# A change to a kernel

A Trainium2 kernel in raw Bass. Each change is traced through the code before it is run; then its result is given, and at the end why.

## The inputs

From the reference program:

~~~python
kernel_name = 'mk_seq_postln_d1_jaxref_r4_d7de12'
~~~

The reference program's inputs, by name, type and shape:

~~~text
L0_attn_x: float32 [1, 2048, 1024]
L0_attn_Wqkv: float32 [1024, 768]
L0_attn_bqkv: float32 [768]
L0_attn_Wo: float32 [256, 1024]
L0_attn_bo: float32 [1024]
L0_ffn_gate_qweight: int32 [128, 2752]
L0_ffn_gate_scales: float32 [8, 2752]
L0_ffn_gate_qzeros: int32 [8, 344]
L0_ffn_gate_g_idx: int32 [1024]
L0_ffn_up_qweight: int32 [128, 2752]
L0_ffn_up_scales: float32 [8, 2752]
L0_ffn_up_qzeros: int32 [8, 344]
L0_ffn_up_g_idx: int32 [1024]
L0_ffn_down_qweight: int32 [344, 1024]
L0_ffn_down_scales: float32 [21, 1024]
L0_ffn_down_qzeros: int32 [21, 128]
L0_ffn_down_g_idx: int32 [2752]
~~~

## The kernel

This version passes the check below. Parts that the changes do not touch are left out, as marked.

~~~python
import numpy as np
import concourse.bass as bass
from concourse import mybir
from concourse.alu_op_type import AluOpType as ALU
ACT = mybir.ActivationFunctionType
F32 = mybir.dt.float32
F32R = mybir.dt.float32r
BF16 = mybir.dt.bfloat16
I32 = mybir.dt.int32
AX_X = mybir.AxisListType.X
P = 128
BANK = 512
TOKENS, HID, HEAD, INTER = 2048, 1024, 256, 2752
PACK, BITS = 8, 4
EPS = 1e-5
CHUNK = 512
CHUNKS = TOKENS // CHUNK
TT = CHUNK // P
KT = HID // P
HT = HEAD // P
NKEY = TOKENS // P
KB = TOKENS // BANK
NH = HID // BANK
HALF = TOKENS // 2
HALVES = TOKENS // HALF
HC = HALF // BANK
HTT = HALF // P
PAIR = 2 * P
PAIRS = -(-INTER // PAIR)
INTER_PAD = PAIRS * PAIR
GROUPS_IN = HID // 128
GROUPS_DOWN = INTER // 128
BLOCKS = PAIRS + 1
ROW_IN = PAIR + PAIR // 2
ROW_DOWN = HID + HID // 2
QUAD = 4
UNIT = QUAD * PAIR
assert UNIT == HID and QUAD * ROW_IN == ROW_DOWN
SBUF_FIRST = 16512
class Map:
    def __init__(self, nc, at):
        self.nc, self.at = nc, at
    def put(self, name, shape, dtype):
        t = self.nc.alloc_sbuf_tensor_at(name, shape, dtype, offset=self.at)
        self.at += -(-int(np.prod(shape[1:])) * (2 if dtype == BF16 else 4) // 32) * 32
        assert self.at <= self.nc.sbuf_usable_end, (name, self.at)
        return t
class Steps:
    def __init__(self, eng, sem, value):
        self.eng, self.sem, self.value = eng, sem, value
    def mark(self, ins):
        ins.then_inc(self.sem, 1)
        self.value = self.value + 1
    def wait(self):
        self.eng.wait_ge(self.sem, self.value)
def wait_apart(eng, keep, sem, value):
    value = value if isinstance(value, int) else eng.to_reg(value)
    eng.wait_ge(keep["const"], 3)
    eng.wait_ge(sem, value)
def three_pass(pe, out, lhs, rhs, first, last):
    pe.matmul(out, lhs[0], rhs[0], start=first, stop=False)
    pe.matmul(out, lhs[0], rhs[1], start=False, stop=False)
    return pe.matmul(out, lhs[1], rhs[0], start=False, stop=last)
def phase_qkv(nc, d, ps, keep, sem):
    m = Map(nc, keep["end"])
# ... lines 66 to 68 left out
    x_f32 = m.put("a_x_f32", [P, KT, CHUNK], F32)
    x_hi = m.put("a_x_hi", [P, KT, CHUNK], F32R)
    x_lo = m.put("a_x_lo", [P, KT, CHUNK], F32R)
    q_hl = m.put("a_q_hl", [P, 2, HT, CHUNK], F32R)
    v_f32 = m.put("a_v_f32", [P, TT, HEAD], F32)
# ... lines 74 to 84 left out
    zbf["up"] = m.put("a_zbf_up", [P, INTER_PAD], BF16)
    assert m.at <= keep["end"] + 4 * KT * 3 * HEAD
    tab_in, tab_out, z_done = sem("a_tab_in"), sem("a_tab_out"), sem("a_z_done")
    k_hi, k_lo, v_hi, v_lo = keep["k_hi"], keep["k_lo"], keep["v_hi"], keep["v_lo"]
# ... lines 89 to 91 left out
    q_out = sem("a_q_out")
    whi_done, wlo_done = sem("a_whi_done"), sem("a_wlo_done")
    xhi_done, xlo_done = sem("a_xhi_done"), sem("a_xlo_done")
    x_used = sem("a_x_used")
    qk_ready, v_ready = sem("a_qk_ready"), sem("a_v_ready")
# ... lines 97 to 104 left out
    def unpack_zeros(dve, step):
        for n, (name, groups) in enumerate((("gate", GROUPS_IN), ("up", GROUPS_IN), ("down", GROUPS_DOWN))):
            words = zp[name].shape[1]
            if n:
                dve.wait_ge(z_done, n)
            for j in range(PACK):
                ins = dve.tensor_scalar(znib[0:groups, 0:words, j], zp[name][0:groups, :], BITS * j, 15,
                                        ALU.logical_shift_right, ALU.bitwise_and)
            step.mark(ins)
            step.wait()
            dve.tensor_scalar(zbf[name][0:groups, :], znib[0:groups, 0:words, :].rearrange("g w j -> g (w j)"),
                              1.0, None, ALU.add).then_inc(z_done, 1)
    def form_rows(dve, step):
        for name, groups, stride in (("gate", GROUPS_IN, BLOCKS), ("up", GROUPS_IN, BLOCKS), ("down", GROUPS_DOWN, 1)):
            g, out = g_idx[name], keep["row_" + name]
            a, b = gi_a[:, 0:g.shape[1]], gi_b[:, 0:g.shape[1]]
            for make in (lambda: dve.tensor_copy(a, g[:, :]),
                         lambda: dve.tensor_scalar(b, a, 0.0, float(groups), ALU.is_lt, ALU.mult),
                         lambda: dve.tensor_tensor(b, a, b, ALU.add),
                         lambda: dve.tensor_scalar(a, b, 0.0, float(groups - 1), ALU.max, ALU.min),
                         lambda: dve.tensor_scalar(out, a, float(stride), None, ALU.mult)):
                step.mark(make())
                step.wait()
    with nc.Block() as block:
        @block.sync
        def _(sp):
# ... lines 131 to 135 left out
            def chunk(c, fetch):
                if fetch:
                    for k in range(KT):
                        sp.wait_ge(xlo_done, KT * c + k + 1)
                        sp.dma_start(x_f32[:, k, :], x_src[k][:, bass.ts(c + 1, CHUNK)]).then_inc(x_in[k], 16)
                sp.wait_ge(qklo_done, 4 * c + 4 + 2)
                sp.dma_start(q_dst[c], q_hl[:, :, :, :].rearrange("p s h t -> p (s h t)").bitcast(F32)
                             ).then_inc(q_out, 16)
# ... lines 144 to 152 left out
        def _(pool):
# ... lines 154 to 156 left out
            for name in ("gate", "up"):
                tab = d["table_" + name].rearrange("(g b) w -> g b w", b=BLOCKS)
                src = d["scales_" + name].rearrange("g (b n) -> g b n", n=PAIR)
                pool.dma_start(tab[:, 0:PAIRS, 0:PAIR], src).then_inc(tab_out, 16)
                pool.dma_start(tab[:, PAIRS:BLOCKS, 0:PAIR], src[:, 0:1, :]).then_inc(tab_out, 16)
            pool.dma_start(d["table_down"][:, 0:HID], d["scales_down"]).then_inc(tab_out, 16)
            pool.memset(keep["ident"][:, :], 0.0).then_inc(keep["const"], 1)
# ... lines 164 to 167 left out
            for n, name in enumerate(("gate", "up")):
                pool.wait_ge(z_done, n + 1)
                tab = d["table_" + name].rearrange("(g b) w -> g b w", b=BLOCKS)
                src = zbf[name][0:GROUPS_IN, :].bitcast(F32).rearrange("g (b n) -> g b n", n=PAIR // 2)
                pool.dma_start(tab[:, 0:PAIRS, PAIR:ROW_IN], src).then_inc(tab_out, 16)
                pool.dma_start(tab[:, PAIRS:BLOCKS, PAIR:ROW_IN], src[:, 0:1, :]).then_inc(tab_out, 16)
            pool.wait_ge(z_done, 3)
            pool.dma_start(d["table_down"][:, HID:ROW_DOWN], zbf["down"][0:GROUPS_DOWN, 0:HID].bitcast(F32)
# ... lines 176 to 178 left out
        def _(act):
            for k in range(KT):
                act.wait_ge(w_in[k], 16)
                act.activation(w_hi[:, k, :], w_f32[:, k, :], ACT.Copy).then_inc(whi_done, 1)
                act.wait_ge(x_in[k], 16)
                act.activation(x_hi[:, k, :], x_f32[:, k, :], ACT.Copy).then_inc(xhi_done, 1)
            act.wait_ge(bias_in, 32)
            def chunk(c, fetch):
# ... lines 187 to 194 left out
                if fetch:
                    for k in range(KT):
# ... lines 197 to 199 left out
                        else:
                            act.wait_ge(v_ready, TT * c + TT)
                        act.activation(x_hi[:, k, :], x_f32[:, k, :], ACT.Copy).then_inc(xhi_done, 1)
                for t in range(TT):
                    act.wait_ge(v_done, TT * c + TT + t + 1)
                    act.activation(v_hi[:, bass.ds(c * TT + t, 1), :].rearrange("p a h -> p (a h)"),
                                   v_f32[:, t, :], ACT.Copy).then_inc(vhi_done, 1)
            act.sem_inc(q_out, 16)
            with act.Fori(0, CHUNKS - 1) as c:
# ... lines 209 to 211 left out
        def _(dve):
            dve.sem_inc(qklo_done, 4)
            dve.sem_inc(v_done, TT)
            for k in range(KT):
                dve.wait_ge(whi_done, k + 1)
                dve.tensor_tensor(w_lo[:, k, :], w_f32[:, k, :], w_hi[:, k, :].bitcast(F32), ALU.subtract
                                  ).then_inc(wlo_done, 1)
                dve.wait_ge(xhi_done, k + 1)
                dve.tensor_tensor(x_lo[:, k, :], x_f32[:, k, :], x_hi[:, k, :].bitcast(F32), ALU.subtract
                                  ).then_inc(xlo_done, 1)
            dve.wait_ge(tab_in, 16 * 6)
            dve.wait_ge(wlo_done, KT)
            step = Steps(dve, sem("a_step"), 0)
            unpack_zeros(dve, step)
            form_rows(dve, step)
            dve.wait_ge(bias_in, 32)
            def chunk(c, fetch):
                for f in range(4):
# ... lines 230 to 234 left out
                    dve.scalar_tensor_tensor(out=lo, in0=ps[:, f, :], scalar=bias_col[:, f:f + 1], in1=hi.bitcast(F32),
                                             op0=ALU.add, op1=ALU.subtract).then_inc(qklo_done, 1)
                if fetch:
                    for k in range(KT):
                        dve.wait_ge(xhi_done, KT * (c + 1) + k + 1)
                        dve.tensor_tensor(x_lo[:, k, :], x_f32[:, k, :], x_hi[:, k, :].bitcast(F32), ALU.subtract
                                          ).then_inc(xlo_done, 1)
                for t in range(TT):
                    dve.wait_ge(v_ready, TT * c + t + 1)
# ... lines 244 to 256 left out
        def _(pe):
            with pe.Fori(0, CHUNKS) as c:
                for k in range(KT):
                    pe.wait_ge(wlo_done, k + 1)
                    pe.wait_ge(xlo_done, KT * c + k + 1)
                    for f in range(4):
                        if k == 0:
# ... lines 264 to 267 left out
                        if k == KT - 1:
                            mm.then_inc(qk_ready, 1)
                for k in range(KT):
                    for t in range(TT):
# ... lines 272 to 276 left out
                        if k == KT - 1 and t < TT - 1:
                            mm.then_inc(v_ready, 1)
                    mm.then_inc(x_used if k < KT - 1 else v_ready, 1)
def layer_norm_steps(dve, keep, x, stats, mv, step, var_done):
    for h in range(NH):
        ins = dve.bn_stats(stats[:, h, :], x[:, h * BANK:(h + 1) * BANK])
    step.mark(ins)
    wait_apart(dve, keep, step.sem, step.value)
    dve.bn_aggr(mv, stats[:, :, :].rearrange("p h s -> p (h s)")).then_inc(var_done, 1)
def phase_attention(nc, d, ps, keep, sem, feed):
# ... lines 287 to 291 left out
    RING = 4
# ... lines 293 to 317 left out
    with nc.Block() as block:
# ... lines 319 to 329 left out
            def chunk(c):
                for t in range(TT):
                    sp.wait_ge(x1_out[t], 16 * c + 16)
                    sp.dma_start(x[:, t, :], x_tiles[c * TT + t]).then_inc(x_in[t], 16)
                for t in range(TT):
                    sp.wait_ge(x1_done, TT * c + t + 1)
                    sp.dma_start(x1_tiles[c * TT + t], x[:, t, :]).then_inc(x1_out[t], 16)
# ... lines 337 to 342 left out
        def _(pool):
            rows = Steps(pool, feed.row_step, 0)
            feed.first_rows(pool, rows)
            rows.wait()
            for u in (GA, GB):
                feed.gather(pool, u)
# ... lines 349 to 360 left out
        def _(act):
            act.wait_ge(wo_in, 32)
            for h in range(HT):
                act.activation(wo_hi[:, h, :], wo_f32[:, h, :], ACT.Copy).then_inc(wohi_done, 1)
            def chunk(c, fetch):
                for t in range(TT):
# ... lines 367 to 375 left out
                for k in range(NKEY):
                    act.wait_ge(pt_ready, NKEY * c + k + 1)
                    if k >= RING:
                        act.wait_ge(pv_done, (NKEY - 1) * c + k - RING + 1)
                    act.activation(pt_hi[:, k % RING, :], ps[:, k % 2, :], ACT.Copy).then_inc(pthi_done, 1)
                for h in range(HT):
                    act.wait_ge(o_ready, c + 1)
                    act.activation(o_hi[:, h, :], ps[:, 2 + h, :], ACT.Copy).then_inc(ohi_done, 1)
            with act.Fori(0, CHUNKS - 1) as c:
                chunk(c, True)
            chunk(CHUNKS - 1, False)
        @block.vector
        def _(dve):
# ... lines 389 to 393 left out
            def low(c, k):
                dve.wait_ge(pthi_done, NKEY * c + k + 1)
                dve.tensor_tensor(pt_lo[:, k % RING, :], ps[:, k % 2, :], pt_hi[:, k % RING, :].bitcast(F32),
                                  ALU.subtract).then_inc(ptlo_done, 1)
            def add(j, t):
                dve.wait_ge(proj_ready, TT * j + t + 1)
                dve.wait_ge(bo_added, TT * j + t + 1)
                dve.scalar_tensor_tensor(out=x[:, t, :], in0=ps[:, NH * t:NH * t + NH, :].rearrange("p b n -> p (b n)"),
                                         scalar=row_inv[:, t:t + 1], in1=x[:, t, :], op0=ALU.mult, op1=ALU.add
                                         ).then_inc(proj_added, 1)
            def statistics(j, t, step):
                dve.wait_ge(proj_added, TT * j + TT + t + 1)
                layer_norm_steps(dve, keep, x[:, t, :], stats, mv[:, t, :], step, var_done)
            def normalise(j, t):
                dve.wait_ge(rstd_done, TT * j + t + 1)
                dve.tensor_scalar(x[:, t, :], x[:, t, :], mv[:, t, 0:1], rstd[:, t:t + 1], ALU.subtract, ALU.mult
                                  ).then_inc(x1_done, 1)
# ... lines 411 to 446 left out
            FIRST, STEPS = TT + 1, 2 * TT + 1
# ... lines 448 to 460 left out
        def _(pe):
            def project(j, t):
                for n in range(NH):
                    for h in range(HT):
                        lhs = [o[:, h, t * P:(t + 1) * P] for o in (o_hi, o_lo)]
                        rhs = [w[:, h, n * BANK:(n + 1) * BANK] for w in (wo_hi, wo_lo)]
                        mm = three_pass(pe, ps[:, NH * t + n, :], lhs, rhs, h == 0, h == HT - 1)
                mm.then_inc(proj_ready, 1)
            def chunk(c):
                first = isinstance(c, int)
# ... lines 471 to 474 left out
                for t in range(TT):
# ... lines 476 to 479 left out
                    for b in range(KB):
                        for h in range(HT):
                            lhs = [q_hl[:, s, h, t * P:(t + 1) * P] for s in range(2)]
                            rhs = [k[:, h, b * BANK:(b + 1) * BANK] for k in (k_hi, k_lo)]
                            mm = three_pass(pe, ps[:, KB * (t % 2) + b, :], lhs, rhs, h == 0, h == HT - 1)
                    mm.then_inc(scores_ready, 1)
                if not first:
                    for t in range(TT):
                        pe.wait_ge(exp_done, TT * c + 3 + t // 2)
                        project(c - 1, t)
                def turn(k):
                    if k == 0:
                        pe.wait_ge(exp_done, TT * c + TT)
                        if not first:
                            pe.wait_ge(proj_added, TT * c + 2)
                    if k >= 2:
                        pe.wait_ge(ptlo_done, NKEY * c + k - 1)
                    for t in range(TT):
                        tr = pe.transpose(ps[:, k % 2, t * P:(t + 1) * P], prob[:, t, k * P:(k + 1) * P],
                                          keep["ident"][:, :])
                    tr.then_inc(pt_ready, 1)
                turn(0)
                turn(1)
                for k in range(NKEY):
                    pe.wait_ge(ptlo_done, NKEY * c + k + 1)
                    for h in range(HT):
                        lhs = [v[:, k, h * P:(h + 1) * P] for v in (v_hi, v_lo)]
                        rhs = [pt[:, k % RING, :] for pt in (pt_hi, pt_lo)]
                        mm = three_pass(pe, ps[:, 2 + h, :], lhs, rhs, k == 0, k == NKEY - 1)
                    mm.then_inc(pv_done if k < NKEY - 1 else o_ready, 1)
                    if k + 2 < NKEY:
                        turn(k + 2)
# ... lines 512 to 521 left out
DN0, DN1, GA, GB, UA, UB = range(6)
UNITS = 6
GATES = {GA: (0, 0), GB: (0, 1), UA: (1, 0), UB: (1, 1)}
SZ_SLOT = (1, 2, 0, 1, 2, 0)
SZ_FIRST, SZ_PAIR = (128, 64, 64), (128, 80, 80)
SZ_WITH = (16, 16, 64, 80, 80, 128)
PRO = 4
def unit(g, u):
    return g * UNITS + (PRO + u)
class Feed:
    def __init__(self, nc, d, keep, sem):
# ... lines 533 to 540 left out
        self.wt = m.put("f_wt", [P, 2, UNIT], F32)
        self.q_in = m.put("f_q_in", [P, 2, PAIR], I32)
        self.q_dn = m.put("f_q_dn", [P, 2, HID], I32)
        self.silu = m.put("f_silu", [P, 2 * HC, BANK], F32)
        self.x_ring = self.silu[:, :, :].rearrange("p (s n) t -> p s (n t)", s=2)
        self.cur_in = m.put("f_cur_in", [P, 2, KT], I32)
        self.cur_dn = m.put("f_cur_dn", [P, 2], I32)
# ... lines 548 to 554 left out
        self.row_step, self.unit_step = sem("f_row_step"), sem("f_unit_step")
        self.w_made, self.wlo_done = sem("f_w_made"), sem("f_wlo_done")
        self.qdn_src = d["q_down"].rearrange("(t r) n -> t r n", r=P // PACK)
        self.x1_tiles = d["x1_scratch"].rearrange("(h n p) c -> h n p c", h=HALVES, p=P)
    def load_in(self, sp, w, blk):
        sp.dma_start(self.q_in[:, w, :], self.d[("q_gate", "q_up")[w]][blk]).then_inc(self.qin_in[w], 16)
    def load_dn(self, sp, t, blk):
        src = self.qdn_src[2 * blk + t].unsqueeze(1).to_broadcast([P // PACK, PACK, HID])
        sp.dma_start(self.q_dn[:, t, :], src).then_inc(self.qdn_in[t], 16)
    def load_ring(self, sp, h, t):
        sp.dma_start(self.x_ring[:, t % 2, :], self.x1_tiles[h, t]).then_inc(self.ring_in[t % 2], 16)
    def first_rows(self, pool, step):
        for w, name in enumerate(("gate", "up")):
            ins = pool.tensor_copy(self.cur_in[:, w, :], self.keep["row_" + name])
        step.mark(ins)
    def gather(self, pool, u):
        slot = SZ_SLOT[u]
        if u in GATES:
            w, quad = GATES[u]
            table, width = self.d[("table_gate", "table_up")[w]], ROW_IN
            rows = [self.cur_in[:, w, k:k + 1] for k in range(QUAD * quad, QUAD * quad + QUAD)]
        else:
            table, width, rows = self.d["table_down"], ROW_DOWN, [self.cur_dn[:, u:u + 1]]
        for i, row in enumerate(rows):
            pool.indirect_dma_start(out=self.sz[slot][:, i * width:(i + 1) * width], out_offset=None, in_=table,
                                    in_offset=bass.IndirectOffsetOnAxis(ap=row, axis=0)).then_inc(self.sz_in[slot], 16)
    def unpack(self, dve, g, u):
        n, slot, s = unit(g, u), u % 2, SZ_SLOT[u]
        step = Steps(dve, self.unit_step, n * 2)
        val, sz = self.wt[:, slot, :], self.sz[s]
        if not (isinstance(n, int) and n < 2):
            dve.wait_ge(self.wlo_done, n - 1)
        if u in GATES:
            w, quad = GATES[u]
            dve.wait_ge(self.qin_in[w], (g + 1) * 16 + 16)
            for i in range(QUAD):
                ins = dve.tensor_scalar(val.bitcast(I32)[:, i * PAIR:(i + 1) * PAIR], self.q_in[:, w, :],
                                        BITS * (QUAD * quad + i), 15, ALU.logical_shift_right, ALU.bitwise_and)
            ints = val.bitcast(I32).rearrange("p (i n) -> p i n", i=QUAD)
            val = val.rearrange("p (i n) -> p i n", i=QUAD)
            scale = sz.rearrange("p (i w) -> p i w", i=QUAD)[:, :, 0:PAIR]
            zero = sz.bitcast(BF16).rearrange("p (i w) -> p i w", i=QUAD)[:, :, 2 * PAIR:3 * PAIR]
        else:
            dve.wait_ge(self.qdn_in[u], g * 16 + 16)
            ins = dve.tensor_scalar(val.bitcast(I32), self.q_dn[:, u, :], self.shift[:, 0:1], 15,
                                    ALU.logical_shift_right, ALU.bitwise_and)
            ints, scale, zero = val.bitcast(I32), sz[:, 0:HID], sz.bitcast(BF16)[:, 2 * HID:3 * HID]
        step.mark(ins)
        step.wait()
        dve.wait_ge(self.sz_in[s], g * SZ_PAIR[s] + (SZ_FIRST[s] + SZ_WITH[u]))
        step.mark(dve.tensor_tensor(val, ints, zero, ALU.subtract))
        step.wait()
        dve.tensor_tensor(val, val, scale, ALU.mult).then_inc(self.w_made, 1)
def phase_mlp(nc, d, ps, keep, sem, feed):
    m = Map(nc, keep["end_const"])
    x_hi, x_lo = m.put("c_x_hi", [P, KT, HALF], F32R), m.put("c_x_lo", [P, KT, HALF], F32R)
    acc = m.put("c_acc", [P, HTT, HID], F32)
    in_hi, in_lo = m.put("c_in_hi", [P, 2, KT, PAIR], F32R), m.put("c_in_lo", [P, 2, KT, PAIR], F32R)
    dn_hi, dn_lo = m.put("c_dn_hi", [P, 2, HID], F32R), m.put("c_dn_lo", [P, 2, HID], F32R)
    h_hi, h_lo = m.put("c_h_hi", [P, 2, HALF], F32R), m.put("c_h_lo", [P, 2, HALF], F32R)
    stats = m.put("c_stats", [P, HTT, NH, 6], F32)
    mv, var_eps, rstd = m.put("c_mv", [P, HTT, 2], F32), m.put("c_var_eps", [P, HTT], F32), m.put("c_rstd", [P, HTT], F32)
    neg_mean = m.put("c_neg_mean", [P, HTT], F32)
    assert m.at <= feed.start
    silu, x_ring, wt = feed.silu, feed.x_ring, feed.wt
    spare = [t.rearrange("p (s k) n -> p s (k n)", s=2).bitcast(F32) for t in (in_hi[:, 1, :, :], in_lo[:, 1, :, :])]
    x0_tiles = [t[:, s, :] for t in (x_ring, *spare, dn_hi[:, :, :].bitcast(F32)) for s in range(2)]
    x0_in = [sem(f"c_x0_in{t}") for t in range(HTT)]
    ring_in, sz_in, row_step, unit_step, w_made, wlo_done = (
        feed.ring_in, feed.sz_in, feed.row_step, feed.unit_step, feed.w_made, feed.wlo_done)
    acc_in = [sem(f"c_acc_in{t}") for t in range(HTT)]
    out_done = [sem(f"c_out_done{t}") for t in range(HTT)]
    ln_step, eps_step, whi_done = sem("c_ln_step"), sem("c_eps_step"), sem("c_whi_done")
    xt_ready, xhi_done, xlo_done = sem("c_xt_ready"), sem("c_xhi_done"), sem("c_xlo_done")
    gate_ready, up_ready = sem("c_gate_ready"), sem("c_up_ready")
    down_ready = sem("c_down_ready")
    silu_done, h_made, hhi_done, hlo_done = sem("c_silu_done"), sem("c_h_made"), sem("c_hhi_done"), sem("c_hlo_done")
    acc_done = sem("c_acc_done")
    var_done, rstd_done, x2_done = sem("c_var_done"), sem("c_rstd_done"), sem("c_x2_done")
    BLK = 2 * HC
    DN = HTT * NH
    XT = HTT * 2
    assert BLK == 4 and DN == 16
    x1_tiles = d["x1_scratch"].rearrange("(h n p) c -> h n p c", h=HALVES, p=P)
    out_tiles = d["out"].rearrange("(h n p) c -> h n p c", h=HALVES, p=P)
    def halves(eng, body):
        for h in range(HALVES):
            with eng.Fori(0, PAIRS - 1) as p:
                body(h, p, p + h * PAIRS, False)
            body(h, PAIRS - 1, h * PAIRS + PAIRS - 1, True)
            yield h
    def more(h, last):
        return not (last and h == HALVES - 1)
    with nc.Block() as block:
        @block.sync
        def _(sp):
            def body(h, p, g, last):
                if more(h, last):
                    for t in range(2):
                        sp.wait_ge(unit_step, unit(g, DN0 + t) * 2 + 1)
                        feed.load_dn(sp, t, p + 1)
                    sp.wait_ge(unit_step, unit(g, GB) * 2 + 1)
                    feed.load_in(sp, 0, p + 2)
                    if last:
                        sp.wait_ge(hlo_done, g * BLK + 2 * BLK)
                        for t in range(HTT):
                            if t >= 2:
                                sp.wait_ge(xt_ready, XT * (h + 1) + 2 * (t - 2) + 2)
                            feed.load_ring(sp, h + 1, t)
                    sp.wait_ge(unit_step, unit(g, UB) * 2 + 1)
                    feed.load_in(sp, 1, p + 2)
            for t in range(2, HTT):
                sp.dma_start(x0_tiles[t], x1_tiles[0, t]).then_inc(x0_in[t], 16)
# ... lines 668 to 684 left out
        def _(pool):
            def body(h, p, g, last):
                def fetch(u):
                    wait_apart(pool, keep, w_made, unit(g, u) - 2)
                    feed.gather(pool, u)
                step = Steps(pool, row_step, g * 2 + (h + 1))
                for s in (1, 2):
                    pool.wait_ge(sz_in[s], g * SZ_PAIR[s] + SZ_FIRST[s])
                step.mark(pool.tensor_copy(feed.cur_dn[:, :], keep["row_down"][:, bass.ts(p, 2)]))
                step.wait()
                fetch(DN0)
                fetch(DN1)
                wait_apart(pool, keep, sz_in[0], g * SZ_PAIR[0] + SZ_FIRST[0])
                step.mark(pool.tensor_scalar(feed.cur_in[:, :, :], feed.cur_in[:, :, :], 1.0, None, ALU.add))
                step.wait()
                if more(h, last):
                    for u in (GA, GB, UA, UB):
                        fetch(u)
# ... lines 703 to 705 left out
            for h in halves(pool, body):
# ... lines 707 to 711 left out
                for t in range(HTT):
                    pool.wait_ge(var_done, HTT * h + t + 1)
                    step.mark(pool.tensor_scalar(var_eps[:, t:t + 1], mv[:, t, 1:2], EPS, None, ALU.add))
                    step.mark(pool.tensor_scalar(neg_mean[:, t:t + 1], mv[:, t, 0:1], -1.0, None, ALU.mult))
                    step.wait()
                    step.mark(pool.tensor_tensor(out=rstd[:, t:t + 1], in0=var_eps[:, t:t + 1],
                                                 in1=keep["minus_half"][:, 0:1], op=ALU.pow))
                    step.wait()
                    pool.tensor_tensor(out=neg_mean[:, t:t + 1], in0=neg_mean[:, t:t + 1], in1=rstd[:, t:t + 1],
                                       op=ALU.mult).then_inc(rstd_done, 1)
        @block.scalar
        def _(act):
            def in_hi_unit(n, w, half):
                out = in_hi[:, w, QUAD * half:QUAD * (half + 1), :].rearrange("p i n -> p (i n)")
                act.wait_ge(w_made, n + 1)
                act.activation(out, wt[:, half, :], ACT.Copy).then_inc(whi_done, 1)
            def x_hi_quad(h, k, bank):
                act.wait_ge(xt_ready, XT * h + k + 1)
                t, quad = k // 2, k % 2
                act.activation(x_hi[:, QUAD * quad:QUAD * (quad + 1), t * P:(t + 1) * P],
                               ps[:, bank, :].rearrange("p (i t) -> p i t", t=P), ACT.Copy).then_inc(xhi_done, 1)
            def body(h, p, g, last):
                for b in range(BLK):
                    act.wait_ge(gate_ready, g * BLK + b + 1)
                    act.wait_ge(hlo_done, g * BLK + b + 1)
                    act.activation(silu[:, b, :], ps[:, b, :], ACT.Silu).then_inc(silu_done, 1)
                    if b < 2:
                        act.wait_ge(w_made, unit(g, DN0 + b) + 1)
                        act.wait_ge(down_ready, g * DN + DN)
                        act.activation(dn_hi[:, b, :], wt[:, b, :], ACT.Copy).then_inc(whi_done, 1)
                def h_high(b):
                    act.wait_ge(h_made, g * BLK + BLK + b + 1)
                    act.activation(h_hi[:, b // HC, (b % HC) * BANK:(b % HC + 1) * BANK], silu[:, b, :], ACT.Copy
                                   ).then_inc(hhi_done, 1)
                if more(h, last):
                    act.wait_ge(gate_ready, g * BLK + BLK)
                    in_hi_unit(unit(g, GA), 0, 0)
                h_high(0)
                if more(h, last):
                    in_hi_unit(unit(g, GB), 0, 1)
                for b in range(1, BLK):
                    h_high(b)
                turned = last and h < HALVES - 1
                if last:
                    for t in range(HTT + 1):
                        if turned and t < HTT:
                            for k in (2 * t, 2 * t + 1):
                                x_hi_quad(h + 1, k, x_bank(k))
                        if t:
                            act.wait_ge(rstd_done, HTT * h + t)
                            act.activation(acc[:, t - 1, :], acc[:, t - 1, :], ACT.Identity, scale=rstd[:, t - 1:t],
                                           bias=neg_mean[:, t - 1:t]).then_inc(x2_done, 1)
                if more(h, last):
                    act.wait_ge(up_ready, g * BLK + BLK)
                    in_hi_unit(unit(g, UA), 1, 0)
                    in_hi_unit(unit(g, UB), 1, 1)
            act.sem_inc(h_made, BLK)
            act.sem_inc(hlo_done, BLK)
            in_hi_unit(0, 0, 0)
            in_hi_unit(1, 0, 1)
            for k in range(XT):
                x_hi_quad(0, k, x0_bank(k))
            in_hi_unit(2, 1, 0)
# ... lines 775 to 778 left out
                pass
        @block.vector
        def _(dve):
            def w_low(n, slot, hi, lo):
                dve.wait_ge(whi_done, n + 1)
                dve.tensor_tensor(lo, wt[:, slot, :], hi.bitcast(F32), ALU.subtract).then_inc(wlo_done, 1)
            def in_low(n, w, half):
                hi, lo = (t[:, w, QUAD * half:QUAD * (half + 1), :].rearrange("p i n -> p (i n)") for t in (in_hi, in_lo))
                w_low(n, half, hi, lo)
            def x_low_quad(h, k, bank):
                dve.wait_ge(xhi_done, XT * h + k + 1)
                t, quad = k // 2, k % 2
                hi, lo = (x[:, QUAD * quad:QUAD * (quad + 1), t * P:(t + 1) * P] for x in (x_hi, x_lo))
                dve.tensor_tensor(lo, ps[:, bank, :].rearrange("p (i t) -> p i t", t=P), hi.bitcast(F32), ALU.subtract
                                  ).then_inc(xlo_done, 1)
            def body(h, p, g, last):
                turned = last and h < HALVES - 1
                step = Steps(dve, ln_step, HTT * h)
                def h_make(b):
                    dve.wait_ge(up_ready, g * BLK + b + 1)
                    dve.wait_ge(silu_done, g * BLK + b + 1)
                    dve.tensor_tensor(silu[:, b, :], silu[:, b, :], ps[:, 4 + b, :], ALU.mult).then_inc(h_made, 1)
                def h_low(b):
                    dve.wait_ge(hhi_done, g * BLK + b + 1)
                    hi, lo = (t[:, b // HC, (b % HC) * BANK:(b % HC + 1) * BANK] for t in (h_hi, h_lo))
                    dve.tensor_tensor(lo, silu[:, b, :], hi.bitcast(F32), ALU.subtract).then_inc(hlo_done, 1)
                def add(n):
                    t, b = n // NH, n % NH
                    part = acc[:, t, b * BANK:(b + 1) * BANK]
                    dve.wait_ge(down_ready, g * DN + DN + n + 1)
                    if b == 0:
                        dve.wait_ge(acc_in[t], 16 * (h + 1))
                    bank = (4 * t + b) % 8 if turned else n % 8
                    dve.tensor_tensor(part, ps[:, bank, :], part, ALU.add).then_inc(acc_done, 1)
                def add_tile(t):
                    for n in range(NH * t, NH * t + NH):
                        add(n)
                    if turned:
                        for k in (2 * t, 2 * t + 1):
                            x_low_quad(h + 1, k, x_bank(k))
                    if last:
                        dve.wait_ge(acc_done, g * DN + DN + NH * (t + 1))
                        layer_norm_steps(dve, keep, acc[:, t, :], stats[:, t, :, :], mv[:, t, :], step, var_done)
                feed.unpack(dve, g, DN0)
                feed.unpack(dve, g, DN1)
                w_low(unit(g, DN0), 0, dn_hi[:, 0, :], dn_lo[:, 0, :])
                w_low(unit(g, DN1), 1, dn_hi[:, 1, :], dn_lo[:, 1, :])
                if more(h, last):
                    feed.unpack(dve, g, GA)
                h_make(0)
                if more(h, last):
                    in_low(unit(g, GA), 0, 0)
                    feed.unpack(dve, g, GB)
                h_make(1)
                h_low(0)
                if more(h, last):
                    in_low(unit(g, GB), 0, 1)
                h_low(1)
                h_make(2)
                h_low(2)
                h_make(3)
                h_low(3)
                if more(h, last):
                    if turned:
                        for t in range(HTT):
                            add_tile(t)
                    feed.unpack(dve, g, UA)
                    if not turned:
                        add_tile(0)
                        add_tile(1)
                    in_low(unit(g, UA), 1, 0)
                    feed.unpack(dve, g, UB)
                    if not turned:
                        add_tile(2)
                        add_tile(3)
                    in_low(unit(g, UB), 1, 1)
                    for t in range(4, 0 if turned else HTT):
                        add_tile(t)
                else:
                    for t in range(HTT):
                        add_tile(t)
            dve.sem_inc(acc_done, DN)
            in_low(0, 0, 0)
            in_low(1, 0, 1)
            for k in range(XT):
                x_low_quad(0, k, x0_bank(k))
            feed.unpack(dve, -1, UA)
            in_low(2, 1, 0)
            feed.unpack(dve, -1, UB)
            in_low(3, 1, 1)
            for h in halves(dve, body):
                pass
        @block.tensor
        def _(pe):
            def turn(h, k, bank):
                t, quad = k // 2, k % 2
                src = x0_tiles[t] if h == 0 else x_ring[:, t % 2, :]
                if quad == 0:
                    if h == 0 and t >= 2:
                        pe.wait_ge(x0_in[t], 16)
                    else:
                        pe.wait_ge(ring_in[t % 2], 16 * (1 if h == 0 else HTT // 2 * (h - 1) + t // 2 + 2))
                cols = src.rearrange("p (r i) -> p i r", i=PACK)
                for i in range(QUAD):
                    tr = pe.transpose(ps[:, bank, i * P:(i + 1) * P], cols[:, QUAD * quad + i, :], keep["ident"][:, :])
                tr.then_inc(xt_ready, 1)
            def body(h, p, g, last):
                turned = last and h < HALVES - 1
                for w, ready in ((0, gate_ready), (1, up_ready)):
                    for j in range(2):
                        for c in range(HC):
                            b = HC * j + c
                            pe.wait_ge(acc_done, g * DN + 8 + 4 * w + b + 1)
                            for i in range(KT):
                                if i == 0 and b < HC and w == 0:
                                    pe.wait_ge(xlo_done, XT * h + 2 * TT * (c + 1))
                                if b == 0 and i % QUAD == 0:
                                    pe.wait_ge(wlo_done, g * UNITS + 2 * w + i // QUAD + 1)
                                cols, toks = slice(j * P, (j + 1) * P), slice(c * BANK, (c + 1) * BANK)
                                mm = three_pass(pe, ps[:, 4 * w + b, :], (in_hi[:, w, i, cols], in_lo[:, w, i, cols]),
                                                (x_hi[:, i, toks], x_lo[:, i, toks]), i == 0, i == KT - 1)
                            mm.then_inc(ready, 1)
                pe.wait_ge(wlo_done, unit(g, DN1) + 1)
                for t in range(HTT):
                    if t % TT == 0:
                        pe.wait_ge(hlo_done, g * BLK + BLK + HC + t // TT + 1)
                    for b in range(NH):
                        n, e = NH * t + b, 4 * t + b if turned else NH * t + b
                        bank = e % 8
                        if e < 4:
                            pe.wait_ge(silu_done, g * BLK + bank + 1)
                        elif e < 8:
                            pe.wait_ge(h_made, g * BLK + BLK + bank - 4 + 1)
                        else:
                            pe.wait_ge(acc_done, g * DN + DN + (n - 4 if turned else n - 8) + 1)
                        for j in range(2):
                            toks, cols = slice(t * P, (t + 1) * P), slice(b * BANK, (b + 1) * BANK)
                            mm = three_pass(pe, ps[:, bank, :], (h_hi[:, j, toks], h_lo[:, j, toks]),
                                            (dn_hi[:, j, cols], dn_lo[:, j, cols]), j == 0, j == 1)
                        mm.then_inc(down_ready, 1)
                    if turned:
                        for k in (2 * t, 2 * t + 1):
                            if t == 0:
                                pe.wait_ge(silu_done, g * BLK + x_bank(k) + 1)
                            elif t == 1:
                                pe.wait_ge(h_made, g * BLK + BLK + x_bank(k) - 4 + 1)
                            else:
                                pe.wait_ge(xlo_done, XT * (h + 1) + k - 4 + 1)
                            turn(h + 1, k, x_bank(k))
            pe.sem_inc(down_ready, DN)
            for k in range(XT):
                if k >= 8:
                    pe.wait_ge(xlo_done, k - 4 + 1)
                turn(0, k, x0_bank(k))
            for h in halves(pe, body):
                if h < HALVES - 1:
                    pe.wait_ge(acc_done, DN * PAIRS * (h + 1) + 14)
                    pe.wait_ge(xlo_done, XT * (h + 1) + 14)
def x0_bank(k):
    return k if k < 8 else 4 + k % 4
def x_bank(k):
    return (4 * (k // 2) + 2 + k % 2) % 8
def build(nc, d, out):
    d["out"] = out
    sems = {}
    def sem(name):
        sems[name] = nc.alloc_semaphore(name)
        return sems[name]
    d["q_scratch"] = nc.dram_tensor("q_scratch", (CHUNKS, P, 2 * HT * CHUNK), F32).ap()
    d["x1_scratch"] = nc.dram_tensor("x1_scratch", (TOKENS, HID), F32).ap()
    d["table_gate"] = nc.dram_tensor("table_gate", (GROUPS_IN * BLOCKS, ROW_IN), F32).ap()
    d["table_up"] = nc.dram_tensor("table_up", (GROUPS_IN * BLOCKS, ROW_IN), F32).ap()
    d["table_down"] = nc.dram_tensor("table_down", (GROUPS_DOWN, ROW_DOWN), F32).ap()
# ... lines 952 to 964 left out
    with nc.psum_tensor("ps", [P, 8, BANK], F32) as ps:
# ... lines 966 to 969 left out
def _blocks(a, wrap):
    out = np.zeros((P, PAIRS, PAIR), a.dtype)
    out.reshape(P, INTER_PAD)[:, :INTER] = a
    out = out.transpose(1, 0, 2)
    return np.ascontiguousarray(np.concatenate([out, out[:wrap]]))
def _wide(a, n, axis):
    shape = list(a.shape)
    shape[axis] = n
    out = np.zeros(shape, a.dtype)
    out[tuple(slice(0, s) for s in a.shape)] = a
    return out
def kernel(**inputs):
    import concourse.bacc as bacc
    from concourse.bass_utils import run_bass_kernel_spmd
    a = {k.removeprefix("L0_"): np.asarray(v) for k, v in inputs.items()}
    x = a["attn_x"].reshape(TOKENS, HID)
    q_down = _wide(a["ffn_down_qweight"], (PAIRS + 1) * PAIR // PACK, 0)
    q_down[PAIRS * PAIR // PACK:] = q_down[:PAIR // PACK]
    arrays = {
        "x": x,
# ... lines 990 to 1007 left out
        "shift": np.tile(np.arange(0, 32, BITS, dtype=np.int32), P // PACK).reshape(P, 1),
# ... lines 1009 to 1011 left out
    d = {k: nc.dram_tensor(k, v.shape, mybir.dt.from_np(v.dtype), kind="ExternalInput").ap() for k, v in arrays.items()}
    out = nc.dram_tensor("out", (TOKENS, HID), F32, kind="ExternalOutput").ap()
    build(nc, d, out)
    r = run_bass_kernel_spmd(nc, [arrays], core_ids=[0])
    return r.results[0]["out"].reshape(1, TOKENS, HID)
~~~

## The check

Each version is built for the chip and then run in the instruction-level simulator with its race detector on. The run must end, and the outputs must be finite and agree with the reference within bounds. A version can fail by a data race, a semaphore race, a deadlock, NaN or inf, wrong values, a read of memory that it has not written, or a refusal by the build. The simulator fills memory that was never written with NaN and refuses most reads of bytes that still belong to an earlier tile.

## Change 1, to the kernel above

~~~diff
--- before.py
+++ after.py
@@ -27,6 +27,8 @@
 HTT = HALF // P
 PAIR = 2 * P
 PAIRS = -(-INTER // PAIR)
+REST = INTER % P
+assert 0 < REST <= P // 2 and (INTER - REST) // P % 2
 INTER_PAD = PAIRS * PAIR
 GROUPS_IN = HID // 128
 GROUPS_DOWN = INTER // 128
@@ -627,6 +629,7 @@
     ln_step, eps_step, whi_done = sem("c_ln_step"), sem("c_eps_step"), sem("c_whi_done")
     xt_ready, xhi_done, xlo_done = sem("c_xt_ready"), sem("c_xhi_done"), sem("c_xlo_done")
     gate_ready, up_ready = sem("c_gate_ready"), sem("c_up_ready")
+    rest_moved = sem("c_rest_moved")
     down_ready = sem("c_down_ready")
     silu_done, h_made, hhi_done, hlo_done = sem("c_silu_done"), sem("c_h_made"), sem("c_hhi_done"), sem("c_hlo_done")
     acc_done = sem("c_acc_done")
@@ -643,6 +646,8 @@
                 body(h, p, p + h * PAIRS, False)
             body(h, PAIRS - 1, h * PAIRS + PAIRS - 1, True)
             yield h
+    def shared(last, b):
+        return last and b >= HC
     def more(h, last):
         return not (last and h == HALVES - 1)
     with nc.Block() as block:
@@ -731,20 +736,33 @@
                 act.activation(x_hi[:, QUAD * quad:QUAD * (quad + 1), t * P:(t + 1) * P],
                                ps[:, bank, :].rearrange("p (i t) -> p i t", t=P), ACT.Copy).then_inc(xhi_done, 1)
             def body(h, p, g, last):
+                if last:
+                    act.wait_ge(wlo_done, unit(g, DN0))
+                    act.activation(in_hi[:, 1, :, P + P // 2:PAIR], in_hi[:, 0, :, P:P + P // 2].bitcast(F32), ACT.Copy
+                                   ).then_inc(rest_moved, 1)
+                gates = g * BLK - h * HC
                 for b in range(BLK):
-                    act.wait_ge(gate_ready, g * BLK + b + 1)
+                    if shared(last, b):
+                        act.wait_ge(up_ready, g * BLK + b + 1)
+                    else:
+                        act.wait_ge(gate_ready, gates + b + 1)
                     act.wait_ge(hlo_done, g * BLK + b + 1)
-                    act.activation(silu[:, b, :], ps[:, b, :], ACT.Silu).then_inc(silu_done, 1)
+                    if shared(last, b):
+                        act.activation(silu[0:REST, b, :], ps[P // 2:P // 2 + REST, b, :], ACT.Silu
+                                       ).then_inc(silu_done, 1)
+                    else:
+                        act.activation(silu[:, b, :], ps[:, b, :], ACT.Silu).then_inc(silu_done, 1)
                     if b < 2:
                         act.wait_ge(w_made, unit(g, DN0 + b) + 1)
                         act.wait_ge(down_ready, g * DN + DN)
                         act.activation(dn_hi[:, b, :], wt[:, b, :], ACT.Copy).then_inc(whi_done, 1)
                 def h_high(b):
                     act.wait_ge(h_made, g * BLK + BLK + b + 1)
-                    act.activation(h_hi[:, b // HC, (b % HC) * BANK:(b % HC + 1) * BANK], silu[:, b, :], ACT.Copy
+                    rows = slice(0, REST if shared(last, b) else P)
+                    act.activation(h_hi[rows, b // HC, (b % HC) * BANK:(b % HC + 1) * BANK], silu[rows, b, :], ACT.Copy
                                    ).then_inc(hhi_done, 1)
                 if more(h, last):
-                    act.wait_ge(gate_ready, g * BLK + BLK)
+                    act.wait_ge(gate_ready, gates + (HC if last else BLK))
                     in_hi_unit(unit(g, GA), 0, 0)
                 h_high(0)
                 if more(h, last):
@@ -797,11 +815,14 @@
                 def h_make(b):
                     dve.wait_ge(up_ready, g * BLK + b + 1)
                     dve.wait_ge(silu_done, g * BLK + b + 1)
-                    dve.tensor_tensor(silu[:, b, :], silu[:, b, :], ps[:, 4 + b, :], ALU.mult).then_inc(h_made, 1)
+                    rows, bank = (slice(0, REST), b) if shared(last, b) else (slice(0, P), 4 + b)
+                    dve.tensor_tensor(silu[rows, b, :], silu[rows, b, :], ps[rows, bank, :], ALU.mult
+                                      ).then_inc(h_made, 1)
                 def h_low(b):
                     dve.wait_ge(hhi_done, g * BLK + b + 1)
-                    hi, lo = (t[:, b // HC, (b % HC) * BANK:(b % HC + 1) * BANK] for t in (h_hi, h_lo))
-                    dve.tensor_tensor(lo, silu[:, b, :], hi.bitcast(F32), ALU.subtract).then_inc(hlo_done, 1)
+                    rows = slice(0, REST if shared(last, b) else P)
+                    hi, lo = (t[rows, b // HC, (b % HC) * BANK:(b % HC + 1) * BANK] for t in (h_hi, h_lo))
+                    dve.tensor_tensor(lo, silu[rows, b, :], hi.bitcast(F32), ALU.subtract).then_inc(hlo_done, 1)
                 def add(n):
                     t, b = n // NH, n % NH
                     part = acc[:, t, b * BANK:(b + 1) * BANK]
@@ -819,6 +840,10 @@
                     if last:
                         dve.wait_ge(acc_done, g * DN + DN + NH * (t + 1))
                         layer_norm_steps(dve, keep, acc[:, t, :], stats[:, t, :, :], mv[:, t, :], step, var_done)
+                if last:
+                    dve.wait_ge(wlo_done, unit(g, DN0))
+                    dve.tensor_copy(in_lo[:, 1, :, P + P // 2:PAIR], in_lo[:, 0, :, P:P + P // 2].bitcast(F32)
+                                    ).then_inc(rest_moved, 1)
                 feed.unpack(dve, g, DN0)
                 feed.unpack(dve, g, DN1)
                 w_low(unit(g, DN0), 0, dn_hi[:, 0, :], dn_lo[:, 0, :])
@@ -884,20 +909,25 @@
                 tr.then_inc(xt_ready, 1)
             def body(h, p, g, last):
                 turned = last and h < HALVES - 1
+                def product(w, j, c, ready, bank):
+                    pe.wait_ge(acc_done, g * DN + 8 + bank + 1)
+                    for i in range(KT):
+                        if i == 0 and j == 0 and w == 0:
+                            pe.wait_ge(xlo_done, XT * h + 2 * TT * (c + 1))
+                        if j == 0 and c == 0 and i % QUAD == 0:
+                            pe.wait_ge(wlo_done, g * UNITS + 2 * w + i // QUAD + 1)
+                        cols, toks = slice(j * P, (j + 1) * P), slice(c * BANK, (c + 1) * BANK)
+                        mm = three_pass(pe, ps[:, bank, :], (in_hi[:, w, i, cols], in_lo[:, w, i, cols]),
+                                        (x_hi[:, i, toks], x_lo[:, i, toks]), i == 0, i == KT - 1)
+                    mm.then_inc(ready, 1)
                 for w, ready in ((0, gate_ready), (1, up_ready)):
-                    for j in range(2):
+                    for j in range(1 if last else 2):
                         for c in range(HC):
-                            b = HC * j + c
-                            pe.wait_ge(acc_done, g * DN + 8 + 4 * w + b + 1)
-                            for i in range(KT):
-                                if i == 0 and b < HC and w == 0:
-                                    pe.wait_ge(xlo_done, XT * h + 2 * TT * (c + 1))
-                                if b == 0 and i % QUAD == 0:
-                                    pe.wait_ge(wlo_done, g * UNITS + 2 * w + i // QUAD + 1)
-                                cols, toks = slice(j * P, (j + 1) * P), slice(c * BANK, (c + 1) * BANK)
-                                mm = three_pass(pe, ps[:, 4 * w + b, :], (in_hi[:, w, i, cols], in_lo[:, w, i, cols]),
-                                                (x_hi[:, i, toks], x_lo[:, i, toks]), i == 0, i == KT - 1)
-                            mm.then_inc(ready, 1)
+                            product(w, j, c, ready, 4 * w + HC * j + c)
+                if last:
+                    pe.wait_ge(rest_moved, 2 * (h + 1))
+                    for c in range(HC):
+                        product(1, 1, c, up_ready, HC + c)
                 pe.wait_ge(wlo_done, unit(g, DN1) + 1)
                 for t in range(HTT):
                     if t % TT == 0:
@@ -905,7 +935,9 @@
                     for b in range(NH):
                         n, e = NH * t + b, 4 * t + b if turned else NH * t + b
                         bank = e % 8
-                        if e < 4:
+                        if e < 4 and shared(last, bank):
+                            pe.wait_ge(h_made, g * BLK + BLK + bank + 1)
+                        elif e < 4:
                             pe.wait_ge(silu_done, g * BLK + bank + 1)
                         elif e < 8:
                             pe.wait_ge(h_made, g * BLK + BLK + bank - 4 + 1)
@@ -913,13 +945,14 @@
                             pe.wait_ge(acc_done, g * DN + DN + (n - 4 if turned else n - 8) + 1)
                         for j in range(2):
                             toks, cols = slice(t * P, (t + 1) * P), slice(b * BANK, (b + 1) * BANK)
-                            mm = three_pass(pe, ps[:, bank, :], (h_hi[:, j, toks], h_lo[:, j, toks]),
-                                            (dn_hi[:, j, cols], dn_lo[:, j, cols]), j == 0, j == 1)
+                            rows = slice(0, REST if shared(last, HC * j) else P)
+                            mm = three_pass(pe, ps[:, bank, :], (h_hi[rows, j, toks], h_lo[rows, j, toks]),
+                                            (dn_hi[rows, j, cols], dn_lo[rows, j, cols]), j == 0, j == 1)
                         mm.then_inc(down_ready, 1)
                     if turned:
                         for k in (2 * t, 2 * t + 1):
                             if t == 0:
-                                pe.wait_ge(silu_done, g * BLK + x_bank(k) + 1)
+                                pe.wait_ge(h_made, g * BLK + BLK + x_bank(k) + 1)
                             elif t == 1:
                                 pe.wait_ge(h_made, g * BLK + BLK + x_bank(k) - 4 + 1)
                             else:
~~~

### Trace

1. The diff, hunk by hunk.
- Constants: REST = 2752 % 128 = 64. The asserts hold: 0 < 64 <= 64, and 2688/128 = 21 is odd.
- New semaphore `rest_moved`, and helper `shared(last, b)`, true for b = 2, 3 of a last body.
- Scalar: a copy from in_hi[:,0,:,128:192] to in_hi[:,1,:,192:256]; `gates` = 4g - 2h; Silu of banks 2 and 3 reads PSUM rows 64..127 into silu rows 0..63; `h_high` uses rows 0..63; the wait before GA changes.
- Vector: `h_make` and `h_low` on 64 rows with bank b instead of 4+b; the same move for in_lo.
- Tensor: `product`, with gate j=1 dropped in a last body and a shared product into banks 2, 3; down matmuls with K = 64 for j=1; waits on `h_made` replace `silu_done` for banks 2, 3 and for the turns at t == 0.

2. Does the arithmetic stay the same? PAIRS = 11, so the last block covers columns 2560..2815, of which 192 are real. Half j=0 is full, and j=1 has 64 real columns. In `product(1, 1, c, ...)` the stationary columns are 128..255 of in[1]: 128..191 hold up, and 192..255 now hold gate columns 128..191. Output rows 0..63 are therefore up and rows 64..127 gate. Silu reads `ps[P // 2:P // 2 + REST, b, :]` and `h_make` multiplies by ps[0:64, b]. The pairing is column by column. The dropped rows are padding beyond 2752, and down skips the same rows in h and dn, so no real term is lost.

3. Are the moved sources complete? Both moves wait `wlo_done >= unit(g, DN0)` = 6g+4. For g=10 that is 64, so units 0..63 are finished, and unit(9, UB) = 54+4+5 = 63. GA, GB, UA and UB for g=10 are units 60..63. Each low part is subtracted after `whi_done`, so in_hi is also complete. For h=1, g=21, the bound is 130 and unit(20, UB) = 129. The same-engine read after write that the Trainium skill (VectorE, the DRAIN section) warns about is covered, since Vector waits on its own semaphore.

4. Can a move overwrite bytes in use? On Tensor, columns 192..255 of in[1] were last read by the previous body's up j=1 products. UA and UB of this pair were loaded only after `up_ready >= g*BLK + BLK` of that body. This body's up j=0 reads columns 0..127 only. The spare x0 tiles are long finished at g=10. No overlap.

5. Can the sources be overwritten early? in_hi[:,0] is next written by `in_hi_unit(unit(g, GA), 0, 0)`, on Scalar after its waits for `up_ready` at b = 2, 3, which the shared product raises only after Tensor's wait for `rest_moved`; in_lo[:,0] by `in_low`, on Vector after its wait for that unit's `whi_done`. Tensor's gate reads are covered by `gate_ready >= gates + HC`. The shared product reads in[1], whose next writer waits `up_ready >= 4g+4`: two from j=0 and two shared. Closed.

6. `gate_ready` counts. Ten bodies give 40, and the last gives 2, so 42. For h=0, g=10: gates = 40, waits 41 and 42, then 42 for GA. For h=1, g=11: gates = 44-2 = 42, waits 43..46. A middle body g=15: 58, waits 59..62; before it 42+16 = 58. Last g=21: gates = 82, and 42+40 = 82. Exact in every trip.

7. `rest_moved` has two incrementers. PE waits 2 for h=0 and 4 for h=1. Neither engine can reach its second move before PE has passed the first wait, because the last body's up products feed both. So only one set of increments meets each wait.

8. Is there a cycle? In a last body Tensor goes gate banks 0, 1, up banks 4, 5, then waits for the moves. Both moves stand at the start of their bodies and need only earlier units. Scalar's silu b=2 waits up_ready 4g+3, given by the shared product, which needs no silu. Vector's `w_low` DN0 and DN1 need Scalar after b=0 and b=1 only. `h_make(0)` needs up_ready 4g+1. GA's high copy follows b=3, after which `in_low` GA proceeds. `h_made` for b=2, 3 comes before any add, so the new waits at t=0 close no loop.

9. PSUM banks 2 and 3. The shared product waits `acc_done >= 16g+11` and 16g+12, the adds n=10, 11 of the previous pair in those banks. Scalar's read follows `up_ready`; Vector's read follows `silu_done`. Down e=2, 3 wait `h_made >= 4g+4+bank+1`, and the starting credit of 4 makes that precisely h_make(bank), which itself followed the silu. In the turned body the x_bank(0), x_bank(1) = 2, 3 transposes wait the same.

10. Banks 6 and 7 lose the product whose `acc_done` wait protected the previous adds n=14, 15. Could down e=6 or the turned x_bank(2)=6 write too soon? They wait `h_made` for b=2 and b=3. Those instructions stand after the previous body's adds on Vector. The skill (VectorE, DRAIN) says an unheld next op can start earlier, so that passage alone does not prove completion. There is more: the adds precede this body's `feed.unpack`, whose `step.wait()` and later chained results come before `w_low`, and Tensor's own `wlo_done >= unit(g, DN1) + 1` comes later still. The skill also gives the VectorE queue as strict FIFO. The adds have retired before h_make(2); closed on that in-order chain.

11. Banks 4 and 5 at h=1, p=0: after the turned body, n=14, 15 use banks 4, 5. The gate c=1 condition, now `j == 0 and w == 0`, still waits xlo_done for all 16 quads, the last two of which Vector issues after those adds. It is equivalent to the old `b < HC and w == 0`.

12. Down operands: h_hi and h_lo rows 0..63 for j=1 are written by `h_high` and `h_low` with the same slice; dn uses the same rows. Tensor waits hlo_done for b=2 (t<4) and b=3 (t>=4). Each group still starts with j=0 `start` over 128 output rows and stops at j=1; M stays 128. K=64 at partition 0 is an aligned start. Stale silu rows 64..127 are never read.

13. Legality: Scalar reads PSUM from partition 64 and writes SBUF from 0, with 64 lanes each, both at quadrant starts. The moves are strided SBUF copies with the partition in dim 0. Copying values already in F32R changes nothing. `h_make` has one PSUM input. No SBUF is added.

14. The ring load over silu waits `hlo_done >= 4g+8`, after every read by `h_high` and `h_low`. Lines 668 to 684, 703 to 705, 707 to 711 and 775 to 778 are left out; whether they wait on `gate_ready` is not visible.

15. Forecast: the counts, the column pairing and the bank hand-overs all agree. The riskiest new access is the shared product's read of the moved columns, closed by `pe.wait_ge(rest_moved, 2 * (h + 1))` together with the moves' `wlo_done` waits. Next is the reuse of banks 6 and 7, closed by Vector's order and `h_made`. A pass is expected.

Verdict before the run: it passes the check (chance of passing: 86 in 100).

### Result

The version passed the check.

## Why change 1 passed

A near version failed with a semaphore race:

~~~text
SemaphoreRace: PE (I-5006) increments semaphore 210:c_up_ready from 42 to 44 and is not ordered after DVE (I-3805)'s wait for it >= 41, which can be met by PE (I-4929) (incremented it to 41) and also by this update: on hardware the wait may pass after either.
~~~

From that version to this one:

~~~diff
--- before.py
+++ after.py
@@ -741,6 +741,10 @@
                     act.activation(in_hi[:, 1, :, P + P // 2:PAIR], in_hi[:, 0, :, P:P + P // 2].bitcast(F32), ACT.Copy
                                    ).then_inc(rest_moved, 1)
+                gates = g * BLK - h * HC
                 for b in range(BLK):
-                    act.wait_ge(gate_ready, g * BLK + b + 1)
+                    if shared(last, b):
+                        act.wait_ge(up_ready, g * BLK + b + 1)
+                    else:
+                        act.wait_ge(gate_ready, gates + b + 1)
                     act.wait_ge(hlo_done, g * BLK + b + 1)
                     if shared(last, b):
@@ -759,5 +763,5 @@
                                    ).then_inc(hhi_done, 1)
                 if more(h, last):
-                    act.wait_ge(gate_ready, g * BLK + BLK)
+                    act.wait_ge(gate_ready, gates + (HC if last else BLK))
                     in_hi_unit(unit(g, GA), 0, 0)
                 h_high(0)
@@ -924,6 +928,5 @@
                     pe.wait_ge(rest_moved, 2 * (h + 1))
                     for c in range(HC):
-                        product(1, 1, c, gate_ready, HC + c)
-                    pe.sem_inc(up_ready, HC)
+                        product(1, 1, c, up_ready, HC + c)
                 pe.wait_ge(wlo_done, unit(g, DN1) + 1)
                 for t in range(HTT):
~~~

The easiest place to break was how `up_ready` is raised for the shared banks. Each count must mean that a product has finished.

After ten bodies `up_ready` is 40. The body at g = 10 brings it to 42 with up j=0, and the shared products bring it to 43 and 44. Here `product(1, 1, c, up_ready, HC + c)` reaches `mm.then_inc(ready, 1)`, so each of the four counts is posted by the last matmul of its own group. The Trainium skill states that matmuls complete in program order (TensorE), so `h_make(0)`'s wait for 41 can only be met by the first.

The near version sent the shared products to `gate_ready` and then ran `pe.sem_inc(up_ready, HC)`. The message names that update, from 42 to 44, as unordered after DVE's wait for at least 41. The skill's PSUM page gives the mechanism: semaphore operations are sequencer instructions, which do not wait for earlier matmuls to complete. A bare +2 landing on 40 could release the wait before its product is done. That this would harm a chip is likely, but not run.

Moving the increments left `gate_ready` with two counts per last body. `gates = g * BLK - h * HC` and `HC if last else BLK` match that, while the shared Silu waits on `up_ready`.

The trace in hindsight. The forecast was right. 

Steps 5, 6 and 8 carry the decision. Recounted, `gate_ready` is 42 after h=0, the waits at g=11 are 43 to 46, and gates is 82 at g=21. Step 5 counts four `up_ready` increments per last body, and step 8 places the shared ones on the shared product.

The gap is that no step asks what kind of instruction posts `up_ready`, or whether a later update could meet the wait for 41, which is the risk the near run exposes. Step 7 asks that kind of question for `rest_moved` alone.

The pass agrees with the bank 6 and 7 argument of step 10 in the simulator; the chip was not run. Step 14 leaves the unprinted lines open without resting the verdict on them.

To carry over. When a change moves matmul groups to another semaphore, check that every increment stays on the matmul that finishes its group rather than in a bare `sem_inc`, then recount each wait on both semaphores.
